# A change to a kernel

A Trainium2 kernel in raw Bass. Each change is traced through the code before it is run; then its result is given, and at the end why.

## The inputs

The reference program's inputs, by name, type and shape:

~~~text
L0_attn_x: float32 [4, 512, 128]
L0_attn_Wq: float32 [128, 128]
L0_attn_Wk: float32 [8, 128]
L0_attn_Wv: float32 [8, 128]
L0_attn_Wf: float32 [128, 128]
L0_attn_bf: float32 [128]
L0_ffn_gate_kernel: float32 [128, 16]
L0_ffn_gate_bias: float32 [16]
L0_ffn_w_gate: float32 [16, 128, 64]
L0_ffn_w_up: float32 [16, 128, 64]
L0_ffn_w_down: float32 [16, 64, 128]
L0_ffn_sw_gate: float32 [128, 128]
L0_ffn_sw_up: float32 [128, 128]
L0_ffn_sw_down: float32 [128, 128]
~~~

## The kernel

This version passes the check below. Parts that the changes do not touch are left out, as marked.

~~~python
from contextlib import ExitStack
import concourse.bass as bass
from concourse import mybir
ALU = mybir.AluOpType
ACT = mybir.ActivationFunctionType
AX = mybir.AxisListType
F32 = mybir.dt.float32
F32R = mybir.dt.float32r
P = 128
NB, SEQ, D = 4, 512, 128
NT = SEQ // P
E, M = 16, 64
CH = E * M // P + 1
NP2 = CH - 1
GROUPS, TOP_GROUPS, TOP_K, ROUTE_SCALE = 4, 2, 4, 2.5
# ... lines 16 to 22 stand in the diff
G4 = 4
NG = NB * G4
B32, B64 = SEQ // 32, SEQ // 64
W32, W64 = 96, 128
# ... lines 27 to 32 stand in the diff
PASS = NB * CH
SLOTS = PASS + DOWN_LAG
FFN1, ATTN, FFN2 = 0, 1, 2
# ... lines 36 to 65 stand in the diff
XA_STATS = {(FFN1, 22): 0, (FFN1, 30): 1, (ATTN, 1): 2, (ATTN, 5): 3}
XA_NORM = {(FFN1, 23): 0, (FFN1, 31): 1, (ATTN, 2): 2, (ATTN, 6): 3}
XA_COLUMNS = {(FFN1, 25): 0, (ATTN, 0): 1, (ATTN, 4): 2, (ATTN, 8): 3}
Q_PROJ = {(FFN1, 26): 0, (ATTN, 1): 1, (ATTN, 5): 2, (ATTN, 9): 3}
KV_PROJ = {(FFN1, 27): 0, (ATTN, 1): 1, (ATTN, 5): 2, (ATTN, 9): 3}
# ... lines 71 to 77 stand in the diff
    return max(0, DEEP - 1 - DOWN_LAG + (n + 1) // 2 - n)
def chunks(kind, s, lag):
    if kind == ATTN:
        return []
    first = PASS if kind == FFN2 else 0
    def slot(n):
        return n - first + lag + (extra(n) if lag and kind == FFN1 else 0)
# ... lines 85 to 91 stand in the diff
        def sb(name, shape, dt=F32):
            return ctx.enter_context(nc.sbuf_tensor(name, shape, dt))
        def ps(name, shape):
            return ctx.enter_context(nc.psum_tensor(name, shape, F32))
        def sem(name):
            return ctx.enter_context(nc.semaphore(name))
        X = sb("X", [P, NB, NT, D])
        wg_hi, wg_lo = sb("wg_hi", [P, CH * P], F32R), sb("wg_lo", [P, CH * P], F32R)
        wu_hi, wu_lo = sb("wu_hi", [P, CH * P], F32R), sb("wu_lo", [P, CH * P], F32R)
        wd_sb = sb("wd_sb", [P, CH * D])
        gk_raw = sb("gk_raw", [P, E])
        gk_parts = sb("gk_parts", [P, 2, E], F32R)
# ... lines 104 to 112 stand in the diff
        zeros = sb("zeros", [2 * PARTS, 2 * PAD])
        stats, mv = sb("stats", [P, NT, 6]), sb("mv", [P, NT, 2])
        var_eps, rstd, shift = sb("var_eps", [P, NT]), sb("rstd", [P, NT]), sb("shift", [P, NT])
        xn = sb("xn", [P, NT, D])
        xt_hi, xt_lo = sb("xt_hi", [P, 2, SEQ], F32R), sb("xt_lo", [P, 2, SEQ], F32R)
        r_exp, r_logit_lo, r_logit = sb("r_exp", [P, NT, E]), sb("r_logit_lo", [P, NT, E]), sb("r_logit", [P, NT, E])
        r_den, r_score, r_choice = sb("r_den", [P, NT, E]), sb("r_score", [P, NT, E]), sb("r_choice", [P, NT, E])
# ... lines 120 to 129 left out
        comb = sb("comb", [P, NT, 32])
        comb_t = sb("comb_t", [E, SEQ])
# ... lines 132 to 141 left out
        v_one = sb("v_one", [P, 2, B64, 32])
# ... lines 143 to 149 left out
        max_t = sb("max_t", [P, 2, 32])
        probs = sb("probs", [P, 2, 4, SEQ])
# ... lines 152 to 158 stand in the diff
        def ring_at(n):
            return raw[:, (n - RING) * SEQ:(n - RING + 1) * SEQ] if RING <= n < DEEP else ring[:, n % RING]
        pG, pU = ps("pG", [P, 2, SEQ]), ps("pU", [P, 2, SEQ])
        pY = ps("pY", [P, 2, SEQ])
        p0, p1 = ps("p0", [P, SEQ]), ps("p1", [P, SEQ])
        comb_dram = nc.dram_tensor("comb_dram", (2, E, SEQ), F32, kind="Internal").ap()
        q_dram = nc.dram_tensor("q_dram", (2, NH, PARTS, SEQ), F32, kind="Internal").ap()
# ... lines 166 to 170 left out
        x_in = [sem(f"x_in{b}") for b in range(NB)]
        wg_in, wu_in, wd_in = ([sem(f"{w}_in{i}") for i in range(3)] for w in ("wg", "wu", "wd"))
        ident_in_done, gk_in, route_in, attn_w_in, out_done = (
            sem(n) for n in ("ident_in_done", "gk_in", "route_in", "attn_w_in", "out_done"))
        rows_moved, rows_in, pads_in = sem("rows_moved"), sem("rows_in"), sem("pads_in")
        zeroed, diag_zeroed, pads_zeroed, v_zeroed, warm = (
            sem(n) for n in ("zeroed", "diag_zeroed", "pads_zeroed", "v_zeroed", "warm"))
# ... lines 178 to 184 stand in the diff
        logits_psum, logits_lo_done, logits_done = sem("logits_psum"), sem("logits_lo_done"), sem("logits_done")
        gate_exp_done, route_step = sem("gate_exp_done"), sem("route_step")
        comb_psum, comb_t_done, comb_stored = sem("comb_psum"), sem("comb_t_done"), sem("comb_stored")
        c_in = [sem(f"c_in{e}") for e in range(CRING)]
        g_psum, u_psum, silu_done, gu_done = sem("g_psum"), sem("u_psum"), sem("silu_done"), sem("gu_done")
        hid_done, down_done = sem("hid_done"), sem("down_done")
        y_copied, y_back, x_added = sem("y_copied"), sem("y_back"), sem("x_added")
        astats_done, amv_done, aeps_done, arstd_done, acentred_done, axn_done = (
            sem(n) for n in ("astats_done", "amv_done", "aeps_done", "arstd_done", "acentred_done", "axn_done"))
        xa_psum, xa_hi_done, xa_lo_done = sem("xa_psum"), sem("xa_hi_done"), sem("xa_lo_done")
        q_psum, q_hi_done, q_lo_done = sem("q_psum"), sem("q_hi_done"), sem("q_lo_done")
        kv_psum, k_hi_done, k_lo_done, v_cols_done, v_psum, v_done = (
            sem(n) for n in ("kv_psum", "k_hi_done", "k_lo_done", "v_cols_done", "v_psum", "v_done"))
        q_stored, k_stored = sem("q_stored"), sem("k_stored")
        q_stage_in, q_rep_done = sem("q_stage_in"), sem("q_rep_done")
        k_diag_in = [sem(f"k_diag_in{i}") for i in range(2)]
        q_t_in = [sem(f"q_t_in{i}") for i in range(2)]
        m_in = [sem(f"m_in{i}") for i in range(2)]
        k_t_in = [sem(f"k_t_in{i}") for i in range(G4)]
        s_psum, max_done, m_hi_done, m_lo_done, m_t_done = (
            sem(n) for n in ("s_psum", "max_done", "m_hi_done", "m_lo_done", "m_t_done"))
        st_psum, exp_done, pv_psum, o_copied, back_psum = (
            sem(n) for n in ("st_psum", "exp_done", "pv_psum", "o_copied", "back_psum"))
        o_inv_done, o_norm_done, ot_psum, ot_copied, attn_psum, attn_added = (
            sem(n) for n in ("o_inv_done", "o_norm_done", "ot_psum", "ot_copied", "attn_psum", "attn_added"))
        def wait(eng, s, n):
            if n > 0:
                eng.wait_ge(s, n)
# ... lines 213 to 216 left out
        def _(sp):
            x_t = x.rearrange("(u t p) d -> u p t d", p=P, t=NT)
            out_t = out.rearrange("(u t p) d -> u p t d", p=P, t=NT)
            sp.dma_start(X[:, 0], x_t[0]).then_inc(x_in[0], 16)
            sp.dma_start(gk_raw[:], gk).then_inc(gk_in, 16)
            sp.dma_start(ident[:], ident_in).then_inc(ident_in_done, 16)
            for i in range(3):
                sp.dma_start(third(wg_raw, i), third(wg, i)).then_inc(wg_in[i], 16)
                sp.dma_start(third(wu_raw, i), third(wu, i)).then_inc(wu_in[i], 16)
            sp.dma_start(gbias_sb[:], gbias).then_inc(route_in, 16)
            sp.dma_start(tri[:], tri_in).then_inc(route_in, 16)
            sp.dma_start(X[:, 1], x_t[1]).then_inc(x_in[1], 16)
            for i in range(3):
                sp.dma_start(third(wd_sb, i), third(wd, i)).then_inc(wd_in[i], 16)
            for b in (2, 3):
                sp.dma_start(X[:, b], x_t[b]).then_inc(x_in[b], 16)
            def combine_weights(r):
                sp.wait_ge(comb_t_done, r + 1)
                sp.dma_start(comb_dram[r % 2], comb_t[:]).then_inc(comb_stored, 16)
                sp.wait_ge(comb_stored, 16 * (r + 1))
                for e in range(NP2):
                    if r > 0:
                        sp.wait_ge(hid_done, hids(CH * (r - 1) + e))
                    sp.dma_start(c_all[:, e], comb_dram[r % 2, 2 * e:2 * e + 2].unsqueeze(0)
                                 .to_broadcast([M, 2, SEQ])).then_inc(c_in[e], 16)
            def store_q(a):
# ... lines 243 to 247 left out
                sp.dma_start(dst[:, 0:HD], q_hi[:].bitcast(F32)).then_inc(q_stored, 16)
                sp.dma_start(dst[:, HD:2 * HD], q_hi[:].bitcast(F32)).then_inc(q_stored, 16)
                sp.wait_ge(q_lo_done, a + 1)
                sp.dma_start(dst[:, 2 * HD:3 * HD], q_lo[:].bitcast(F32)).then_inc(q_stored, 16)
            def store_k(a):
                dst = k_dram[a % 2, :, PAD:PAD + SEQ]
                if a >= 2:
                    sp.wait_ge(k_t_in[G4 - 1], 16 * (a - 1))
                sp.wait_ge(k_hi_done, a + 1)
                sp.dma_start(dst[0:HD], k_hi[:].bitcast(F32)).then_inc(k_stored, 16)
                sp.dma_start(dst[2 * HD:3 * HD], k_hi[:].bitcast(F32)).then_inc(k_stored, 16)
                sp.wait_ge(k_lo_done, a + 1)
                sp.dma_start(dst[HD:2 * HD], k_lo[:].bitcast(F32)).then_inc(k_stored, 16)
            def load_k_diag(a, h):
                sp.wait_ge(k_stored, 48 * (a + 1))
                if a > 0:
                    sp.wait_ge(s_psum, 2 * (G4 * (a - 1) + 2 * h + 2))
# ... lines 265 to 268 left out
            def load_q_stage(a):
                sp.wait_ge(q_stored, 48 * (a + 1))
                wait(sp, q_rep_done, 2 * a)
                rows = q_dram[a % 2].rearrange("(c j) r t -> j r c t", j=4)
                for j in range(4):
                    sp.dma_start(q_stage[PARTS * j:PARTS * (j + 1)].bitcast(F32), rows[j]).then_inc(q_stage_in, 16)
# ... lines 275 to 281 left out
            def load_k_t(a, g):
                sp.wait_ge(k_stored, 48 * (a + 1))
                if a > 0:
                    sp.wait_ge(st_psum, 4 * (G4 * (a - 1) + g + 1))
                sp.dma_start(k_t[0:PARTS, 2 * g:2 * g + 2].bitcast(F32),
                             windows(k_dram[a % 2], P * g, 2, 64, W64)).then_inc(k_t_in[g], 16)
            def store_out(b):
                sp.wait_ge(x_added, NB + b + 1)
                sp.dma_start(out_t[b], X[:, b]).then_inc(out_done, 16)
# ... lines 291 to 298 stand in the diff
            sp.dma_start(mask32_dram, mask32_in).then_inc(rows_moved, 16)
            sp.wait_ge(rows_moved, 4 * 16)
            sp.wait_ge(pads_zeroed, 1)
            k_all = k_dram.rearrange("u r t -> (u r) t")
            sp.dma_start(windows(k_all, 0, 2, PAD + SEQ, PAD), zeros[:].rearrange("p (s k) -> p s k", s=2))\
                .then_inc(pads_in, 16)
            for kind, lo, hi in ((0, 0, 1), (1, 1, B64 - 1), (2, B64 - 1, B64)):
                sp.dma_start(k_t[PARTS:KQ, lo:hi].bitcast(F32),
                             krows_dram[:, kind:kind + 1].to_broadcast([KQ - PARTS, hi - lo, W64])).then_inc(rows_in, 16)
            for h in range(2):
                sp.dma_start(q_t[PARTS:KQ - 2, h].bitcast(F32).rearrange("p n (b q) -> p (n b) q", q=64),
                             qrows_dram.unsqueeze(1).to_broadcast([KQ - 2 - PARTS, 2 * NH, 64])).then_inc(rows_in, 16)
            sp.wait_ge(diag_zeroed, 1)
            sp.dma_start(q_rep[4 * PARTS:P].bitcast(F32).rearrange("p h b c q -> p (h b c) q"),
                         eye32_dram.unsqueeze(1).to_broadcast([32, 4 * B32, 32])).then_inc(rows_in, 16)
            for h in range(2):
                rows = k_diag[4 * PARTS:P, h].bitcast(F32).rearrange("p b j k -> p (b j) k")
# ... lines 316 to 365 left out
            for h in range(2):
                sp.wait_ge(x_added, UNITS + h)
                tiles = slice(h * NT // 2, (h + 1) * NT // 2)
                sp.dma_start(out_t[NB - 1][:, tiles], X[:, NB - 1, tiles]).then_inc(out_done, 16)
            sp.wait_ge(out_done, 16 * (NB + 1))
        @block.gpsimd
        def _(pool):
            pool.memset(half[:], -0.5).then_inc(zeroed, 1)
            pool.memset(r_masked[:], PICKED).then_inc(zeroed, 1)
            pool.memset(comb[:], 0.0).then_inc(zeroed, 1)
            def rstd_of(r):
                pool.wait_ge(eps_done, r + 1)
                wait(pool, xn_done, NT * r)
                pool.tensor_tensor(rstd[:], var_eps[:], half[:], ALU.pow).then_inc(rstd_done, 1)
            def normalize_attention(a):
                pool.wait_ge(aeps_done, a + 1)
                pool.tensor_tensor(arstd[:], avar_eps[:], half[:], ALU.pow).then_inc(arstd_done, 1)
                wait(pool, xa_psum, a)
                pool.tensor_tensor(axn[:], X[:, a], amv[:, :, 0:1].to_broadcast([P, NT, D]), ALU.subtract)\
                    .then_inc(acentred_done, 1)
                pool.wait_ge(acentred_done, a + 1)
                pool.tensor_tensor(axn[:], axn[:], arstd[:].unsqueeze(2).to_broadcast([P, NT, D]), ALU.mult)\
                    .then_inc(axn_done, 1)
            def hid(n):
                pool.wait_ge(gu_done, n + 1)
# ... lines 391 to 396 stand in the diff
                for part in range(2):
                    pool.dma_start(q_t[KQ - 2 + part:KQ - 1 + part, n % 2].bitcast(F32)
                                   .rearrange("p h t -> p (h t)").rearrange("p (r q) -> p r q", q=32),
                                   max_t[part:P:2, n % 2]).then_inc(m_in[n % 2], 16)
            def spread_q(a, h):
                pool.wait_ge(q_stage_in, 64 * (a + 1))
                if a > 0:
                    pool.wait_ge(s_psum, 2 * (G4 * (a - 1) + 2 * h + 2))
# ... lines 405 to 409 left out
            pool.memset(zeros[:], 0.0).then_inc(pads_zeroed, 1)
            pool.memset(k_diag[:].bitcast(F32), 0.0).then_inc(diag_zeroed, 1)
            pool.memset(v_one[:], 0.0).then_inc(zeroed, 1)
            pool.wait_ge(zeroed, 4)
            pool.memset(v_one[:, :, :, HD:HD + 1], 1.0).then_inc(zeroed, 1)
            for slot in TIMELINE:
                kind, t = slot
                if slot in X_STATS:
                    rstd_of(X_STATS[slot])
# ... lines 419 to 428 stand in the diff
        def _(act):
            def normalize(r):
                act.wait_ge(shift_done, r + 1)
                wait(act, xt_psum, r)
                for t in range(NT if r > 0 else NT // 2):
                    act.activation(xn[:, t], X[:, r % NB, t], ACT.Identity, bias=shift[:, t:t + 1],
                                   scale=rstd[:, t:t + 1]).then_inc(xn_done, 1)
            def columns_hi(r):
                act.wait_ge(xt_psum, r + 1)
                wait(act, u_psum, CH * (r - 1))
                act.activation(xt_hi[:, r % 2], p0[:], ACT.Copy).then_inc(xt_hi_done, 1)
            def logits_lo(r):
                act.wait_ge(logits_psum, r + 1)
                act.activation(r_logit_lo[:], p0[:, 0:NT * 2 * E].rearrange("p (t h e) -> p t h e", t=NT, h=2)
                               [:, :, 1, :], ACT.Copy).then_inc(logits_lo_done, 1)
            def gate_exp(r):
                act.wait_ge(logits_done, r + 1)
                act.activation(r_exp[:], r_logit[:], ACT.Exp, scale=-1.0).then_inc(gate_exp_done, 1)
# ... lines 447 to 453 stand in the diff
                    act.wait_ge(w_lo_dve, 6)
                elif n >= DEEP:
                    act.wait_ge(down_done, n - (DEEP if n < DEEP + RING else RING) + 1)
                act.activation(ring_at(n), pG[:, n % 2], ACT.Silu).then_inc(silu_done, 1)
            def copy_y(u):
                act.wait_ge(down_done, CH * (u + 1))
# ... lines 460 to 470 stand in the diff
                act.wait_ge(xa_psum, a + 1)
                wait(act, kv_psum, a)
                act.activation(xa_hi[:], p0[:], ACT.Copy).then_inc(xa_hi_done, 1)
            def q_high(a):
                act.wait_ge(q_psum, a + 1)
                wait(act, q_stored, 48 * a)
                act.activation(q_hi[:], p0[:], ACT.Copy).then_inc(q_hi_done, 1)
            def kv_high(a):
                act.wait_ge(kv_psum, a + 1)
                wait(act, k_stored, 48 * a)
                act.activation(k_hi[:], p0[0:HD, :], ACT.Copy).then_inc(k_hi_done, 1)
                wait(act, v_psum, a)
                act.activation(v_cols[32:64, PAD:PAD + SEQ], p0[32:64, :], ACT.Copy).then_inc(v_cols_done, 1)
            def exps(n, i):
                act.wait_ge(st_psum, 4 * n + i + 1)
                wait(act, pv_psum, n - 1)
                if n == 0 and i == 0:
                    act.wait_ge(down_done, DEEP)
                act.activation(probs[:, n % 2, i], pU[:, i % 2], ACT.Exp).then_inc(exp_done, 1)
            def copy_o(n):
                act.wait_ge(pv_psum, n + 1)
# ... lines 492 to 502 stand in the diff
                act.wait_ge(wg_in[i], 16)
                act.activation(third(wg_hi, i), third(wg_raw, i), ACT.Copy).then_inc(w_hi_done, 1)
                act.wait_ge(wu_in[i], 16)
                act.activation(third(wu_hi, i), third(wu_raw, i), ACT.Copy).then_inc(w_hi_done, 1)
# ... lines 507 to 514 left out
            for slot in TIMELINE:
# ... lines 516 to 526 left out
                if slot in X_COLUMNS:
                    columns_hi(X_COLUMNS[slot])
                if slot in LOGITS:
                    logits_lo(LOGITS[slot])
                    gate_exp(LOGITS[slot])
                if kind == ATTN and 0 <= t - 2 < NG:
                    exps(t - 2, 0)
# ... lines 534 to 544 stand in the diff
                    kv_high(KV_PROJ[slot])
                if slot in COMB:
                    combine_columns(COMB[slot])
            for h in range(2):
                cols = slice(h * SEQ // 2, (h + 1) * SEQ // 2)
                act.wait_ge(down_done, CH * UNITS)
                act.wait_ge(y_back, UNITS - 1)
                act.activation(y_sb[:, cols], pY[:, (UNITS - 1) % 2, cols], ACT.Copy).then_inc(y_copied, 1)
        @block.vector
        def _(dve):
            def layernorm(r):
# ... lines 556 to 562 stand in the diff
                wait(dve, shift_done, r)
                for t in range(NT):
                    dve.bn_aggr(mv[:, t], stats[:, t]).then_inc(mv_done, 1)
                dve.wait_ge(mv_done, NT * (r + 1))
                wait(dve, rstd_done, r)
                dve.tensor_scalar(var_eps[:], mv[:, :, 1], EPS, None, ALU.add).then_inc(eps_done, 1)
# ... lines 569 to 572 left out
            def attention_layernorm(a):
                dve.wait_ge(x_added, a + 1)
                for t in range(NT):
                    dve.bn_stats(astats[:, t], X[:, a, t]).then_inc(astats_done, 1)
                dve.wait_ge(astats_done, NT * (a + 1))
                wait(dve, axn_done, a)
                for t in range(NT):
                    dve.bn_aggr(amv[:, t], astats[:, t]).then_inc(amv_done, 1)
                dve.wait_ge(amv_done, NT * (a + 1))
                dve.tensor_scalar(avar_eps[:], amv[:, :, 1], EPS, None, ALU.add).then_inc(aeps_done, 1)
# ... lines 583 to 586 left out
            def sum_logits(r):
                dve.wait_ge(logits_lo_done, r + 1)
                dve.tensor_tensor(r_logit[:], p0[:, 0:NT * 2 * E].rearrange("p (t h e) -> p t h e", t=NT, h=2)
                                  [:, :, 0, :], r_logit_lo[:], ALU.add).then_inc(logits_done, 1)
            def route(run, k):
# ... lines 592 to 648 left out
                elif k == 21:
                    wait(dve, comb_psum, run)
# ... lines 651 to 657 left out
            def add_ffn(u):
                dve.wait_ge(y_back, u + 1)
                slab = X[:, u % NB].rearrange("p t d -> p (t d)")
                dve.scalar_tensor_tensor(slab, p1[:], 0.5, slab, ALU.mult, ALU.add).then_inc(x_added, 1)
            def attention_weights_lo():
                dve.wait_ge(attn_hi_done, 1)
# ... lines 664 to 672 stand in the diff
            def q_low(a):
                dve.wait_ge(q_hi_done, a + 1)
                dve.tensor_tensor(q_lo[:], p0[:], q_hi[:].bitcast(F32), ALU.subtract).then_inc(q_lo_done, 1)
            def k_low(a):
                dve.wait_ge(v_cols_done, a + 1)
                dve.tensor_tensor(k_lo[:], p0[0:HD, :], k_hi[:].bitcast(F32), ALU.subtract).then_inc(k_lo_done, 1)
            def v_rows(a):
                dve.wait_ge(v_psum, a + 1)
                wait(dve, pv_psum, G4 * (a - 1))
                dve.tensor_copy(v_one[:, a % 2, :, 0:HD], p0[:, 0:B64 * 32].rearrange("p (i d) -> p i d", d=32)
                                [:, :, 0:HD]).then_inc(v_done, 1)
            def negated_max(n, h):
                dve.wait_ge(s_psum, 2 * n + h + 1)
                wait(dve, m_lo_done, n)
# ... lines 687 to 689 left out
            def max_columns(n):
                dve.wait_ge(max_done, 2 * n + 2)
                wait(dve, m_t_done, n)
# ... lines 693 to 697 left out
                wait(dve, m_in[n % 2], 32 * (n // 2))
                dve.transpose(max_t[:, n % 2], max_parts[:].rearrange("p j b h -> p (j b h)")).then_inc(m_t_done, 1)
            def output_rows(n):
                back = pY[:, 1].rearrange("p (s r) -> p s r", r=32)
                dve.wait_ge(back_psum, n + 1)
                dve.reciprocal(o_inv[:], back[:, :, HD]).then_inc(o_inv_done, 1)
                dve.wait_ge(o_inv_done, n + 1)
# ... lines 705 to 714 stand in the diff
            layernorm(0)
            def weights_lo(i):
                dve.wait_ge(w_hi_done, 2 * i + 1)
                dve.tensor_tensor(third(wg_lo, i), third(wg_raw, i), third(wg_hi, i).bitcast(F32), ALU.subtract)\
                    .then_inc(w_lo_dve, 1)
                dve.wait_ge(w_hi_done, 2 * i + 2)
                dve.tensor_tensor(third(wu_lo, i), third(wu_raw, i), third(wu_hi, i).bitcast(F32), ALU.subtract)\
# ... lines 722 to 733 left out
            sum_logits(0)
            dve.wait_ge(zeroed, 3)
# ... lines 736 to 742 stand in the diff
                for n in chunks(kind, t, 0):
# ... lines 744 to 750 stand in the diff
                if slot in X_COLUMNS:
                    columns_lo(X_COLUMNS[slot])
                if slot in LOGITS:
# ... lines 754 to 760 stand in the diff
                if slot in XA_COLUMNS:
# ... lines 762 to 767 stand in the diff
                    negated_max(t, 1)
                    max_columns(t)
                if slot in KV_PROJ:
                    k_low(KV_PROJ[slot])
                if slot == (FFN1, 29):
# ... lines 773 to 780 stand in the diff
                dve.scalar_tensor_tensor(tiles, (p0, p1)[h][:, 0:SEQ // 2], 0.5, tiles, ALU.mult, ALU.add)\
                    .then_inc(x_added, 1)
        @block.tensor
        def _(pe):
            def three(dst, w_hi, w_lo, x_hi, x_lo):
                pe.matmul(dst, w_hi, x_hi, start=True, stop=False)
                pe.matmul(dst, w_lo, x_hi, start=False, stop=False)
                return pe.matmul(dst, w_hi, x_lo, start=False, stop=True)
# ... lines 789 to 797 stand in the diff
                    ins = pe.transpose(p0[:, P * t:P * (t + 1)], xn[:, t], ident[:])
                ins.then_inc(xt_psum, 1)
            def logits(r):
                pe.wait_ge(xt_hi_done, r + 1)
                pe.wait_ge(xt_lo_done, r + 1)
                for t in range(NT):
                    tok = slice(P * t, P * (t + 1))
                    dst = p0[:, 2 * E * t:2 * E * (t + 1)]
# ... lines 806 to 809 left out
            def combine_to_columns(r):
                pe.wait_ge(route_step, ROUTE_STEPS * (r + 1))
# ... lines 812 to 824 stand in the diff
                if e == 0:
                    pe.wait_ge(xt_hi_done, u + 1)
# ... lines 827 to 829 left out
                if n == PASS:
                    pe.wait_ge(max_done, 2 * NG)
                wait(pe, silu_done, n - 1)
# ... lines 833 to 835 left out
            def up(n):
# ... lines 837 to 839 left out
                if n == PASS:
                    pe.wait_ge(exp_done, 4 * NG)
                wait(pe, gu_done, n - 1)
# ... lines 843 to 845 left out
            def down(n):
# ... lines 847 to 849 left out
                if e == 0:
                    wait(pe, y_copied, u - 1)
                    if u == 4:
                        pe.wait_ge(o_copied, NG)
                    if u == 5:
                        pe.wait_ge(o_norm_done, NG)
# ... lines 856 to 861 left out
            def y_to_rows(u):
                pe.wait_ge(y_copied, u + 1)
                if u == 0:
                    pe.wait_ge(comb_t_done, 3)
                elif u in (1, 3):
                    pe.wait_ge(x_added, u)
                else:
                    pe.wait_ge(comb_t_done, u + 2)
                for t in range(NT):
                    cols = slice(P * t, P * (t + 1))
                    ins = pe.transpose(p1[:, cols], y_sb[:, cols], ident[:])
                ins.then_inc(y_back, 1)
            def attention_to_columns(a):
# ... lines 875 to 884 stand in the diff
            def q_proj(a):
                if a == 0:
# ... lines 887 to 889 left out
                three(p0[:], wq_hi[:], wq_lo[:], xa_hi[:], xa_lo[:]).then_inc(q_psum, 1)
            def kv_proj(a):
                pe.wait_ge(q_lo_done, a + 1)
                three(p0[:], wkv_hi[:], wkv_lo[:], xa_hi[:], xa_lo[:]).then_inc(kv_psum, 1)
# ... lines 894 to 902 left out
            def scores(n, h):
                a, g = divmod(n, G4)
                wait(pe, max_done, 2 * n + h)
# ... lines 906 to 917 left out
            def key_scores(n, i):
                a, g = divmod(n, G4)
                b, heads = divmod(i, 2)
# ... lines 921 to 924 left out
                if n == 0 and i == 0:
                    pe.wait_ge(gu_done, PASS)
# ... lines 927 to 946 stand in the diff
                if n == 0:
                    pe.wait_ge(y_copied, 4)
                for c in range(4):
                    ins = pe.transpose(pY[:, 1, P * c:P * (c + 1)], o_raw[:, P * c:P * (c + 1)], ident[:])
                ins.then_inc(back_psum, 1)
            def output_to_columns(n):
# ... lines 953 to 984 stand in the diff
            pe.wait_ge(ident_in_done, 16)
# ... lines 986 to 988 left out
            for slot in TIMELINE:
# ... lines 990 to 1001 left out
                if slot in COMB and kind != ATTN:
                    combine_to_columns(COMB[slot])
# ... lines 1004 to 1008 left out
                    down(n)
# ... lines 1010 to 1021 stand in the diff
                if slot in KV_PROJ:
                    kv_proj(KV_PROJ[slot])
                if kind == ATTN and 0 <= t - 4 < NG:
                    output_to_columns(t - 4)
                if slot in COMB and kind == ATTN:
# ... lines 1027 to 1034 stand in the diff
                pe.wait_ge(y_copied, UNITS + h)
                for t in range(NT // 2):
                    cols = slice(h * SEQ // 2 + P * t, h * SEQ // 2 + P * (t + 1))
                    ins = pe.transpose((p0, p1)[h][:, P * t:P * (t + 1)], y_sb[:, cols], ident[:])
                ins.then_inc(y_back, 1)
def kernel(**inputs):
# ... lines 1041 to 1043 left out
    def a(name):
        return np.asarray(inputs[name])
    def put(z):
        return np.ascontiguousarray(z)
    wg = np.concatenate([a("L0_ffn_w_gate").reshape(NP2, 2, D, M).transpose(2, 0, 3, 1).reshape(D, E * M),
                         a("L0_ffn_sw_gate")], 1)
    wu = np.concatenate([a("L0_ffn_w_up").reshape(NP2, 2, D, M).transpose(2, 0, 3, 1).reshape(D, E * M),
                         a("L0_ffn_sw_up")], 1)
    wd = np.concatenate([a("L0_ffn_w_down").reshape(NP2, 2, M, D).transpose(0, 2, 1, 3).reshape(NP2, P, D),
                         a("L0_ffn_sw_down")[None]], 0).transpose(1, 0, 2)
# ... lines 1054 to 1061 stand in the diff
        ok = (np.abs(q - k) <= WINDOW) & (k >= first_key) & (k < limit)
        return np.where(ok, 0.0, MASKED).astype(np.float32)
    mask32 = np.stack([band(32, W32, 0, W32), band(32, W32, -W32, W32), band(32, W32, -W32, 32)], 1)
    krows = np.zeros((KQ - PARTS, 3, W64), np.float32)
    krows[HD:HD + 64] = np.stack([band(64, W64, 0, W64), band(64, W64, -W64, W64), band(64, W64, -W64, 64)], 1)
# ... lines 1067 to 1080 stand in the diff
    nc = bacc.Bacc("TRN2", target_bir_lowering=False, num_devices=1)
    args = [nc.dram_tensor(n, z.shape, mybir.dt.from_np(z.dtype), kind="ExternalInput").ap()
            for n, z in arrays.items()]
    out = nc.dram_tensor("out", (NB * SEQ, D), F32, kind="ExternalOutput").ap()
    macaron(nc, *args, out)
    r = run_bass_kernel_spmd(nc, [arrays], core_ids=[0])
    return r.results[0]["out"].reshape(NB, SEQ, D)
~~~

## The check

Each version is built for the chip and then run in the instruction-level simulator with its race detector on. The run must end, and the outputs must be finite and agree with the reference within bounds. A version can fail by a data race, a semaphore race, a deadlock, NaN or inf, wrong values, a read of memory that it has not written, or a refusal by the build. The simulator fills memory that was never written with NaN and refuses most reads of bytes that still belong to an earlier tile.

## Change 1, to the kernel above

~~~diff
--- before.py
+++ after.py
@@ -16,7 +16,6 @@
 HD, WINDOW = 8, 32
 NH = D // HD
 EPS = 1e-5
-BR = P // 2 + 1
 UNITS = 2 * NB
 PICKED = -1e30
 MASKED = -2.0 ** 100
@@ -27,6 +26,7 @@
 PAD = 32
 KROW = SEQ + 2 * PAD
 PARTS = 3 * HD
+NQ = 4
 KQ = 98
 HID_LAG, DOWN_LAG = 3, 5
 RING, DEEP, CRING = 8, 16, 8
@@ -36,30 +36,31 @@
 def timeline():
     order = [(FFN1, s) for s in range(PASS)]
     late = [(FFN1, s) for s in range(PASS, SLOTS)]
-    for t in range(NG + 3):
+    for t in range(NG + 2):
         order.append((ATTN, t))
         order += late[2 * t:2 * t + 2]
-    order += [(FFN2, 0), (ATTN, NG + 3)]
-    order += [(FFN2, s) for s in range(1, SLOTS)]
+    for t in range(3):
+        order += [(FFN2, t), (ATTN, NG + 2 + t)]
+    order += [(FFN2, s) for s in range(3, SLOTS)]
     return order
 TIMELINE = timeline()
 X_STATS = {(FFN1, 3): 1, (FFN1, 12): 2, (FFN1, 16): 3, (ATTN, 9): 4, (ATTN, 14): 5, (FFN2, 7): 6, (FFN2, 16): 7}
 X_SHIFT = {(FFN1, 4): 1, (FFN1, 13): 2, (FFN1, 17): 3, (ATTN, 10): 4, (ATTN, 15): 5, (FFN2, 8): 6, (FFN2, 17): 7}
-X_NORM = {(FFN1, 5): 1, (FFN1, 14): 2, (FFN1, 18): 3, (ATTN, 11): 4, (ATTN, 16): 5, (FFN2, 9): 6, (FFN2, 18): 7}
-X_COLUMNS = {(FFN1, 6): 1, (FFN1, 15): 2, (FFN1, 19): 3, (ATTN, 12): 4, (FFN2, 1): 5, (FFN2, 10): 6, (FFN2, 19): 7}
-LOGITS = {(FFN1, 7): 1, (FFN1, 16): 2, (FFN1, 20): 3, (ATTN, 13): 4, (FFN2, 2): 5, (FFN2, 11): 6, (FFN2, 20): 7}
+X_NORM = {(FFN1, 5): 1, (FFN1, 14): 2, (FFN1, 18): 3, (ATTN, 10): 4, (ATTN, 16): 5, (FFN2, 9): 6, (FFN2, 18): 7}
+X_COLUMNS = {(FFN1, 6): 1, (FFN1, 15): 2, (FFN1, 19): 3, (ATTN, 11): 4, (FFN2, 1): 5, (FFN2, 10): 6, (FFN2, 19): 7}
+LOGITS = {(FFN1, 7): 1, (FFN1, 16): 2, (FFN1, 20): 3, (ATTN, 12): 4, (FFN2, 2): 5, (FFN2, 11): 6, (FFN2, 20): 7}
 ROUTE_STEPS = 21
 ROUTE = {(FFN1, 0): (0, 0, 3), (FFN1, 1): (0, 3, 6), (FFN1, 2): (0, 6, 9), (FFN1, 4): (0, 9, 12),
          (FFN1, 5): (0, 12, 14), (FFN1, 6): (0, 14, 17), (FFN1, 7): (0, 17, 19), (FFN1, 8): (0, 19, 21),
          (FFN1, 9): (1, 0, 3), (FFN1, 10): (1, 3, 6), (FFN1, 11): (1, 6, 9), (FFN1, 13): (1, 9, 14),
          (FFN1, 14): (1, 14, 18), (FFN1, 15): (1, 18, 21),
          (FFN1, 17): (2, 0, 7), (FFN1, 18): (2, 7, 14), (FFN1, 19): (2, 14, 21),
-         (ATTN, 14): (4, 0, 7), (ATTN, 15): (4, 7, 14), (ATTN, 16): (4, 14, 21)}
+         (ATTN, 13): (4, 0, 7), (ATTN, 14): (4, 7, 14), (ATTN, 15): (4, 14, 21)}
 for _kind, _first, _runs in ((FFN1, 21, (3,)), (FFN2, 3, (5, 6, 7))):
     for _j, _r in enumerate(_runs):
         for _i, (_a, _b) in enumerate(((0, 4), (4, 8), (8, 12), (12, 16), (16, 21))):
             ROUTE[(_kind, _first + CH * _j + _i)] = (_r, _a, _b)
-COMB = {(FFN1, 8): 0, (FFN1, 16): 1, (FFN1, 20): 2, (FFN1, 26): 3, (ATTN, 17): 4, (FFN2, 8): 5, (FFN2, 17): 6,
+COMB = {(FFN1, 8): 0, (FFN1, 16): 1, (FFN1, 20): 2, (FFN1, 26): 3, (ATTN, 16): 4, (FFN2, 8): 5, (FFN2, 17): 6,
         (FFN2, 26): 7}
 Y_COPY = {(FFN1, 20): 0, (FFN1, 24): 1, (FFN1, 33): 2, (ATTN, 3): 3, (FFN2, 15): 4, (FFN2, 24): 5, (FFN2, 33): 6}
 Y_ROWS = {(FFN1, 21): 0, (FFN1, 25): 1, (FFN1, 34): 2, (ATTN, 3): 3, (FFN2, 16): 4, (FFN2, 25): 5, (FFN2, 34): 6}
@@ -71,7 +72,7 @@
 V_ROWS = {(FFN1, 29): 0, (ATTN, 2): 1, (ATTN, 6): 2, (ATTN, 10): 3}
 Q_SPREAD = {(FFN1, 34): (0, 0), (FFN1, 35): (0, 1), (ATTN, 3): (1, 0), (ATTN, 4): (1, 1), (ATTN, 7): (2, 0),
             (ATTN, 8): (2, 1), (ATTN, 11): (3, 0), (ATTN, 12): (3, 1)}
-PROJECT = {(ATTN, 7): 0, (ATTN, 11): 1, (ATTN, 15): 2, (ATTN, 19): 3}
+BIAS = {(FFN1, 33): 0, (ATTN, 1): 1, (ATTN, 5): 2, (ATTN, 9): 3}
 def hids(n):
     return sum(1 for m in range(n + 1) if m % CH < NP2)
 def extra(n):
@@ -85,7 +86,7 @@
     return [n for n in range(first, first + PASS) if slot(n) == s]
 def windows(row, start, count, step, width):
     return bass.AP(tensor=row.tensor, offset=row.offset + start, ap=[list(row.ap[0]), [step, count], [1, width]])
-def macaron(nc, x, wg, wu, wd, gk, gbias, wq, wkv, wf, bias_in, ones_in, ident_in, tri_in, mask32_in, qrows_in,
+def macaron(nc, x, wg, wu, wd, gk, gbias, wq, wkv, wf, bias_in, ident_in, tri_in, mask32_in, qrows_in,
             krows_in, out):
     ctx = ExitStack()
     with ctx:
@@ -104,9 +105,8 @@
         gbias_sb = sb("gbias_sb", [P, E])
         wq_hi, wq_lo = sb("wq_hi", [P, D], F32R), sb("wq_lo", [P, D], F32R)
         wkv_hi, wkv_lo = sb("wkv_hi", [P, P], F32R), sb("wkv_lo", [P, P], F32R)
-        wf_sb = sb("wf_sb", [P, 2, D])
-        bias_raw, bias_parts = sb("bias_raw", [BR, D]), sb("bias_parts", [BR, D], F32R)
-        ones_raw, ones_rows = sb("ones_raw", [BR, P]), sb("ones_rows", [BR, P], F32R)
+        wf_sb = sb("wf_sb", [P, D])
+        bias_sb = sb("bias_sb", [P, D])
         ident = sb("ident", [P, P])
         tri = sb("tri", [P, GROUPS, GROUPS])
         half = sb("half", [P, NT])
@@ -152,7 +152,7 @@
         o_raw = sb("o_raw", [P, SEQ])
         o_inv = sb("o_inv", [P, 16])
         o_norm = sb("o_norm", [P, 16, HD])
-        o_t = sb("o_t", [P, G4, P])
+        o_t = sb("o_t", [P, NQ, P])
         raw = probs[:].rearrange("p a b t -> p (a b t)")
         wg_raw, wu_raw = (raw[:, i * CH * P:(i + 1) * CH * P] for i in range(2))
         wq_raw, wkv_raw, wq_scaled = (o_raw[:, i * P:(i + 1) * P] for i in range(3))
@@ -178,7 +178,7 @@
         gk_hi_done, gk_lo_done = sem("gk_hi_done"), sem("gk_lo_done")
         w_hi_done, w_lo_dve = sem("w_hi_done"), sem("w_lo_dve")
         wq_scaled_done, attn_hi_done, attn_lo_done = sem("wq_scaled_done"), sem("attn_hi_done"), sem("attn_lo_done")
-        bias_hi_done, bias_lo_done = sem("bias_hi_done"), sem("bias_lo_done")
+        bias_added = sem("bias_added")
         stats_done, mv_done, eps_done, rstd_done, shift_done, xn_done = (
             sem(n) for n in ("stats_done", "mv_done", "eps_done", "rstd_done", "shift_done", "xn_done"))
         xt_psum, xt_hi_done, xt_lo_done = sem("xt_psum"), sem("xt_hi_done"), sem("xt_lo_done")
@@ -291,8 +291,7 @@
             sp.dma_start(wq_raw, wq).then_inc(attn_w_in, 16)
             sp.dma_start(wkv_raw, wkv).then_inc(attn_w_in, 16)
             sp.dma_start(wf_sb[:], wf).then_inc(attn_w_in, 16)
-            sp.dma_start(bias_raw[:], bias_in).then_inc(attn_w_in, 16)
-            sp.dma_start(ones_raw[:], ones_in).then_inc(attn_w_in, 16)
+            sp.dma_start(bias_sb[:], bias_in).then_inc(attn_w_in, 16)
             sp.dma_start(krows_dram, krows_in).then_inc(rows_moved, 16)
             sp.dma_start(qrows_dram, qrows_in).then_inc(rows_moved, 16)
             sp.dma_start(eye32_dram, ident_in[0:32, 0:32]).then_inc(rows_moved, 16)
@@ -391,6 +390,11 @@
                 pool.wait_ge(c_in[n % CH], 16 * (n // CH + 1))
                 pool.tensor_tensor(ring_at(n), ring_at(n), c_all[:, n % CH], ALU.mult)\
                     .then_inc(hid_done, 1)
+            def add_bias(a):
+                pool.wait_ge(axn_done, a + 1)
+                pool.wait_ge(attn_w_in, 4 * 16)
+                pool.tensor_tensor(X[:, a], X[:, a], bias_sb[:].unsqueeze(1).to_broadcast([P, NT, D]), ALU.add)\
+                    .then_inc(bias_added, 1)
             def max_rows(n):
                 pool.wait_ge(m_t_done, n + 1)
                 wait(pool, st_psum, 4 * (n - 1))
@@ -419,10 +423,12 @@
                 for n in chunks(kind, t, HID_LAG):
                     if n % CH < NP2:
                         hid(n)
+                if kind == ATTN and 1 <= t <= NG:
+                    max_rows(t - 1)
                 if slot in XA_NORM:
                     normalize_attention(XA_NORM[slot])
-                if kind == ATTN and 1 <= t <= NG:
-                    max_rows(t - 1)
+                if slot in BIAS:
+                    add_bias(BIAS[slot])
                 if slot in Q_SPREAD:
                     spread_q(*Q_SPREAD[slot])
         @block.scalar
@@ -447,7 +453,7 @@
             def combine_columns(r):
                 act.wait_ge(comb_psum, r + 1)
                 wait(act, comb_stored, 16 * r)
-                act.activation(comb_t[:], p1[0:E, :], ACT.Copy).then_inc(comb_t_done, 1)
+                act.activation(comb_t[:], (p0 if r == NB else p1)[0:E, :], ACT.Copy).then_inc(comb_t_done, 1)
             def silu(n):
                 act.wait_ge(g_psum, n + 1)
                 if n == RING:
@@ -460,11 +466,9 @@
                 wait(act, y_back, u)
                 act.activation(y_sb[:], pY[:, u % 2], ACT.Copy).then_inc(y_copied, 1)
             def attention_weights():
-                act.wait_ge(attn_w_in, 5 * 16)
+                act.wait_ge(attn_w_in, 4 * 16)
                 act.mul(wq_scaled, wq_raw, float(HD) ** -0.5).then_inc(wq_scaled_done, 1)
                 act.activation(wkv_hi[:], wkv_raw, ACT.Copy).then_inc(attn_hi_done, 1)
-                act.activation(bias_parts[:], bias_raw[:], ACT.Copy).then_inc(bias_hi_done, 1)
-                act.activation(ones_rows[:], ones_raw[:], ACT.Copy).then_inc(bias_hi_done, 1)
                 act.wait_ge(wq_scaled_done, 1)
                 act.activation(wq_hi[:], wq_scaled, ACT.Copy).then_inc(attn_hi_done, 1)
             def attention_columns(a):
@@ -492,11 +496,12 @@
                 if n == 0:
                     act.wait_ge(attn_lo_done, 2)
                 wait(act, back_psum, n)
-                act.activation(o_raw[:], pY[:, 0], ACT.Copy).then_inc(o_copied, 1)
+                act.activation(o_raw[:].rearrange("p (h b q) -> p b h q", b=2, q=64),
+                               pY[:, 0].rearrange("p (b h q) -> p b h q", b=2, q=64), ACT.Copy).then_inc(o_copied, 1)
             def output_columns(n):
                 act.wait_ge(ot_psum, n + 1)
-                wait(act, attn_psum, n // G4)
-                act.activation(o_t[:, n % G4], p1[:, 0:P], ACT.Copy).then_inc(ot_copied, 1)
+                wait(act, attn_psum, n - NQ + 1)
+                act.activation(o_t[:, n % NQ], p1[:, 0:P], ACT.Copy).then_inc(ot_copied, 1)
             act.wait_ge(gk_in, 16)
             act.activation(gk_parts[:, 0], gk_raw[:], ACT.Copy).then_inc(gk_hi_done, 1)
             def weights_hi(i):
@@ -534,11 +539,11 @@
                     exps(t - 2, 1)
                 if slot in Q_PROJ:
                     q_high(Q_PROJ[slot])
-                if kind == ATTN and 0 <= t - 3 < NG:
-                    copy_o(t - 3)
                 if kind == ATTN and 0 <= t - 2 < NG:
                     exps(t - 2, 2)
                     exps(t - 2, 3)
+                if kind == ATTN and 0 <= t - 3 < NG:
+                    copy_o(t - 3)
                 if kind == ATTN and 0 <= t - 4 < NG:
                     output_columns(t - 4)
                 if slot in KV_PROJ:
@@ -556,7 +561,7 @@
                 if r < NB:
                     dve.wait_ge(x_in[r], 16)
                 else:
-                    dve.wait_ge(attn_added, r - NB + 1)
+                    dve.wait_ge(attn_added, G4 * (r - NB + 1))
                 for t in range(NT):
                     dve.bn_stats(stats[:, t], X[:, r % NB, t]).then_inc(stats_done, 1)
                 dve.wait_ge(stats_done, NT * (r + 1))
@@ -664,9 +669,6 @@
                 dve.tensor_tensor(wkv_lo[:], wkv_raw, wkv_hi[:].bitcast(F32), ALU.subtract).then_inc(attn_lo_done, 1)
                 dve.wait_ge(attn_hi_done, 2)
                 dve.tensor_tensor(wq_lo[:], wq_scaled, wq_hi[:].bitcast(F32), ALU.subtract).then_inc(attn_lo_done, 1)
-                dve.wait_ge(bias_hi_done, 1)
-                dve.tensor_tensor(bias_parts[BR - 1:BR, :], bias_raw[BR - 1:BR, :],
-                                  bias_parts[BR - 1:BR, :].bitcast(F32), ALU.subtract).then_inc(bias_lo_done, 1)
             def attention_columns_lo(a):
                 dve.wait_ge(xa_hi_done, a + 1)
                 dve.tensor_tensor(xa_lo[:], p0[:], xa_hi[:].bitcast(F32), ALU.subtract).then_inc(xa_lo_done, 1)
@@ -705,10 +707,11 @@
                 wait(dve, ot_psum, n)
                 dve.tensor_tensor(o_norm[:], back[:, :, 0:HD], o_inv[:].unsqueeze(2).to_broadcast([P, 16, HD]),
                                   ALU.mult).then_inc(o_norm_done, 1)
-            def add_attention(a):
-                slab = X[:, a].rearrange("p t d -> p (t d)")
-                dve.wait_ge(attn_psum, a + 1)
-                dve.tensor_tensor(slab, p0[:], slab, ALU.add).then_inc(attn_added, 1)
+            def add_attention(n):
+                a, g = divmod(n, G4)
+                dve.wait_ge(attn_psum, n + 1)
+                dve.wait_ge(bias_added, a + 1)
+                dve.tensor_tensor(X[:, a, g], p1[:, P:2 * P], X[:, a, g], ALU.add).then_inc(attn_added, 1)
             dve.memset(ring[:, 0], 0.0).then_inc(warm, 1)
             dve.memset(v_cols[32:64, 0:PAD], 0.0).then_inc(v_zeroed, 1)
             dve.memset(v_cols[32:64, PAD + SEQ:KROW], 0.0).then_inc(v_zeroed, 1)
@@ -736,7 +739,7 @@
             dve.wait_ge(route_in, 32)
             for slot in TIMELINE:
                 kind, t = slot
-                if slot in ROUTE:
+                if slot in ROUTE and kind != ATTN:
                     r, lo, hi = ROUTE[slot]
                     for k in range(lo + 1, hi + 1):
                         route(r, k)
@@ -744,7 +747,7 @@
                     gu(n)
                 if kind == ATTN and t < NG:
                     negated_max(t, 0)
-                if slot in X_STATS:
+                if slot in X_STATS and kind != ATTN:
                     layernorm(X_STATS[slot])
                 if slot in X_SHIFT:
                     shift_of(X_SHIFT[slot])
@@ -754,7 +757,7 @@
                     sum_logits(LOGITS[slot])
                 if slot == (FFN1, 18):
                     attention_weights_lo()
-                if slot in XA_STATS:
+                if slot in XA_STATS and kind != ATTN:
                     attention_layernorm(XA_STATS[slot])
                 if slot in Y_ROWS:
                     add_ffn(Y_ROWS[slot])
@@ -762,6 +765,8 @@
                     attention_columns_lo(XA_COLUMNS[slot])
                 if slot in Q_PROJ:
                     q_low(Q_PROJ[slot])
+                if kind == ATTN and 0 <= t - 5 < NG:
+                    add_attention(t - 5)
                 if kind == ATTN and 0 <= t - 4 < NG:
                     output_rows(t - 4)
                 if kind == ATTN and t < NG:
@@ -773,8 +778,15 @@
                     dve.wait_ge(zeroed, 5)
                 if slot in V_ROWS:
                     v_rows(V_ROWS[slot])
-                if slot in PROJECT:
-                    add_attention(PROJECT[slot])
+                if kind == ATTN:
+                    if slot in X_STATS:
+                        layernorm(X_STATS[slot])
+                    if slot in XA_STATS:
+                        attention_layernorm(XA_STATS[slot])
+                    if slot in ROUTE:
+                        r, lo, hi = ROUTE[slot]
+                        for k in range(lo + 1, hi + 1):
+                            route(r, k)
             for h in range(2):
                 tiles = X[:, NB - 1, h * NT // 2:(h + 1) * NT // 2].rearrange("p t d -> p (t d)")
                 dve.wait_ge(y_back, UNITS + h)
@@ -789,9 +801,9 @@
             def columns(r):
                 pe.wait_ge(xn_done, NT * (r + 1))
                 if r == 4:
-                    pe.wait_ge(attn_added, 2)
+                    pe.wait_ge(v_done, NB)
                 elif r == 5:
-                    pe.wait_ge(attn_added, 4)
+                    pe.wait_ge(comb_t_done, 5)
                 else:
                     wait(pe, logits_done, r)
                 for t in range(NT):
@@ -812,13 +824,13 @@
                 if r in (1, 2):
                     pe.wait_ge(comb_t_done, r)
                 elif r == 4:
-                    pe.wait_ge(ot_copied, 14)
+                    pe.wait_ge(logits_done, 5)
                 elif r == 5:
-                    pe.wait_ge(ot_copied, NG)
+                    pe.wait_ge(attn_added, NG)
                 else:
                     wait(pe, x_added, r - 1)
                 for t in range(NT):
-                    ins = pe.transpose(p1[0:32, P * t:P * (t + 1)], comb[:, t], ident[:])
+                    ins = pe.transpose((p0 if r == NB else p1)[0:32, P * t:P * (t + 1)], comb[:, t], ident[:])
                 ins.then_inc(comb_psum, 1)
             def gate(n):
                 u, e = divmod(n, CH)
@@ -875,10 +887,8 @@
                 pe.wait_ge(axn_done, a + 1)
                 if a == 0:
                     pe.wait_ge(logits_done, NB)
-                elif a < 3:
+                else:
                     pe.wait_ge(v_done, a)
-                else:
-                    pe.wait_ge(attn_added, 1)
                 for t in range(NT):
                     ins = pe.transpose(p0[:, P * t:P * (t + 1)], axn[:, t], ident[:])
                 ins.then_inc(xa_psum, 1)
@@ -927,20 +937,21 @@
                 wait(pe, exp_done, 4 * n + i - 1)
                 pe.matmul(pU[:, i % 2], k_t[:, 2 * g + b], q_t[:, n % 2, 8 * heads:8 * heads + 8, 64 * b:64 * (b + 1)],
                           start=True, stop=True).then_inc(st_psum, 1)
-            def weighted_values(n):
+            def weighted_values(n, b):
                 a, g = divmod(n, G4)
-                pe.wait_ge(exp_done, 4 * n + 4)
-                wait(pe, o_copied, n)
-                if n == 0:
-                    pe.wait_ge(y_copied, 3)
-                if g == 0:
-                    pe.wait_ge(v_done, a + 1)
-                for b in range(2):
-                    for j in range(4):
-                        ins = pe.matmul(pY[32 * j:32 * j + 32, 0, 256 * b:256 * (b + 1)], v_one[:, a % 2, 2 * g + b],
-                                        probs[:, n % 2, 2 * b + j // 2, 256 * (j % 2):256 * (j % 2 + 1)],
-                                        start=True, stop=True)
-                ins.then_inc(pv_psum, 1)
+                if b == 0:
+                    pe.wait_ge(exp_done, 4 * n + 4)
+                    wait(pe, o_copied, n)
+                    if n == 0:
+                        pe.wait_ge(y_copied, 3)
+                    if g == 0:
+                        pe.wait_ge(v_done, a + 1)
+                for j in range(4):
+                    ins = pe.matmul(pY[32 * j:32 * j + 32, 0, 256 * b:256 * (b + 1)], v_one[:, a % 2, 2 * g + b],
+                                    probs[:, n % 2, 2 * b + j // 2, 256 * (j % 2):256 * (j % 2 + 1)],
+                                    start=True, stop=True)
+                if b == 1:
+                    ins.then_inc(pv_psum, 1)
             def output_to_rows(n):
                 pe.wait_ge(o_copied, n + 1)
                 wait(pe, o_norm_done, n)
@@ -953,32 +964,11 @@
                 pe.wait_ge(o_norm_done, n + 1)
                 if n == 0:
                     pe.wait_ge(x_added, 4)
-                elif n == 14:
-                    pe.wait_ge(comb_t_done, 5)
-                else:
-                    pe.wait_ge(ot_copied, n)
+                wait(pe, attn_added, n)
                 pe.transpose(p1[:, 0:P], o_norm[:].rearrange("p s d -> p (s d)"), ident[:]).then_inc(ot_psum, 1)
-            def project(a):
-                pe.wait_ge(ot_copied, G4 * (a + 1))
-                if a == 0:
-                    pe.wait_ge(v_done, 3)
-                    pe.wait_ge(bias_hi_done, 2)
-                    pe.wait_ge(bias_lo_done, 1)
-                elif a == 1:
-                    pe.wait_ge(v_done, 4)
-                elif a == 2:
-                    pe.wait_ge(logits_done, 5)
-                else:
-                    pe.wait_ge(attn_added, 3)
-                pe.matmul(p0[:].rearrange("p (t d) -> p t d", d=D), ones_rows[:],
-                          bias_parts[:].unsqueeze(1).to_broadcast([BR, NT, D]), start=True, stop=False)
-                for g in range(G4):
-                    for i in range(2):
-                        for b in range(2):
-                            rows = slice(64 * b, 64 * (b + 1))
-                            ins = pe.matmul(p0[rows, P * g:P * (g + 1)], o_t[rows, g, 64 * i:64 * (i + 1)],
-                                            wf_sb[rows, i], start=False, stop=g == G4 - 1 and i == 1)
-                ins.then_inc(attn_psum, 1)
+            def project(n):
+                pe.wait_ge(ot_copied, n + 1)
+                pe.matmul(p1[:, P:2 * P], o_t[:, n % NQ], wf_sb[:], start=True, stop=True).then_inc(attn_psum, 1)
             pe.wait_ge(warm, 1)
             for _ in range(4):
                 pe.matmul(pY[:, 1], ring[:, 0, 0:P], ring[:, 0], start=True, stop=True)
@@ -1010,12 +1000,16 @@
                 if kind == ATTN and 0 <= t - 2 < NG:
                     key_scores(t - 2, 0)
                     key_scores(t - 2, 1)
+                if kind == ATTN and 0 <= t - 5 < NG:
+                    project(t - 5)
                 if kind == ATTN and 0 <= t - 4 < NG:
                     output_to_rows(t - 4)
+                if kind == ATTN and 0 <= t - 3 < NG:
+                    weighted_values(t - 3, 0)
                 if kind == ATTN and t < NG:
                     scores(t, 1)
                 if kind == ATTN and 0 <= t - 3 < NG:
-                    weighted_values(t - 3)
+                    weighted_values(t - 3, 1)
                 if kind == ATTN and 0 <= t - 2 < NG:
                     key_scores(t - 2, 2)
                     key_scores(t - 2, 3)
@@ -1027,8 +1021,6 @@
                     combine_to_columns(COMB[slot])
                 if slot in V_ROWS:
                     v_to_rows(V_ROWS[slot])
-                if slot in PROJECT:
-                    project(PROJECT[slot])
             pe.wait_ge(logits_done, UNITS)
             pe.wait_ge(x_added, UNITS - 1)
             for h in range(2):
@@ -1054,8 +1046,7 @@
     wkv = np.zeros((D, P), np.float32)
     wkv[:, 0:HD] = a("L0_attn_Wk").T
     wkv[:, 32:32 + HD] = a("L0_attn_Wv").T
-    wf = a("L0_attn_Wf").T.reshape(4, 2, 2, HD, D).transpose(1, 0, 3, 2, 4).reshape(P // 2, 2, D)
-    wf = np.concatenate([wf, wf], 0)
+    wf = a("L0_attn_Wf").T.reshape(4, 4, HD, D).transpose(1, 0, 2, 3).reshape(D, D)
     def band(queries, width, first_key, limit):
         q = np.arange(queries)[:, None]
         k = np.arange(width)[None, :] - WINDOW
@@ -1067,14 +1058,12 @@
     krows[HD + 64:] = 1.0
     qrows = np.zeros((KQ - 2 - PARTS, 64), np.float32)
     qrows[HD:] = np.eye(64)
-    ones = np.zeros((BR, P), np.float32)
-    ones[[0, BR - 1]] = 1.0
     tri = np.broadcast_to(np.tril(np.ones((GROUPS, GROUPS), np.float32), -1), (P, GROUPS, GROUPS))
     arrays = {
         "x": put(a("L0_attn_x").reshape(NB * SEQ, D)), "wg": put(wg), "wu": put(wu), "wd": put(wd.reshape(P, CH * D)),
         "gk": put(a("L0_ffn_gate_kernel")), "gbias": put(np.broadcast_to(a("L0_ffn_gate_bias"), (P, E))),
         "wq": put(a("L0_attn_Wq").T), "wkv": wkv, "wf": put(wf),
-        "bias_in": put(np.broadcast_to(a("L0_attn_bf"), (BR, D))), "ones_in": ones,
+        "bias_in": put(np.broadcast_to(a("L0_attn_bf"), (P, D))),
         "ident_in": np.eye(P, dtype=np.float32), "tri_in": put(tri), "mask32_in": put(mask32), "qrows_in": qrows,
         "krows_in": krows,
     }
~~~

### Trace

1. Hunks in order.
- Constants: `BR` goes, `NQ = 4` comes.
- Timeline: ATTN 18, 19, 20 interleave with FFN2 0, 1, 2. X_NORM, X_COLUMNS, LOGITS, ROUTE and COMB for run 4 move one slot earlier. `BIAS` replaces `PROJECT`.
- Buffers: `wf_sb` is [P, D], `bias_sb` is new, the bias/ones parts go, `o_t` has NQ slots. Semaphore `bias_added` replaces two.
- SP: one DMA fewer on `attn_w_in`.
- Pool: `add_bias` is new, `max_rows` runs before normalization.
- ACT: combine 4 reads p0; `copy_o` permutes and runs later; `output_columns` has a new wait.
- DVE: per-group `add_attention` on p1[:, P:2P]; ATTN layernorms and routes go to the slot end.
- PE: p0/p1 waits change, `weighted_values` is split, `project` is per group.
- Host: `wf` order, bias shape, no ones.

2. Attention layout. In `weighted_values`, pY[32j+d, 256b+64h+q] holds head 4j+h, since `probs[..., 2b + j//2, 256*(j%2):...]` gives four heads per j. `copy_o` writes with `"p (h b q) -> p b h q"`, so o_raw column is 128h+64b+q. The transpose of chunk c=h puts token 64b+q on partitions and 128h+32j+d in the free dimension. `back` with r=32 has s=4h+j. The `o_norm` row order is therefore (h, j, d). Host `wf`: heads 4j+h reshape to (j, h, HD, D), `transpose(1, 0, 2, 3)` gives (h, j, d). They agree. The matmul `o_t[:, n % NQ]` (K=128, M=128 tokens) by `wf_sb[:]` (N=128) gives token rows for tile g, which is what `X[:, a, g]` holds. Both operands are F32 in SBUF, output F32 in PSUM.

3. Is bank p1 free of collisions among PE, ACT and DVE? The Trainium skill's PSUM page counts any two engines in one bank and quadrant as a collision, even on disjoint columns. For n: the transpose into cols 0:P waits `wait(pe, attn_added, n)`, so DVE's read for n-1 is over; ACT reads after `ot_psum`; `project(n)` waits `ot_copied, n + 1`; DVE reads after `attn_psum`. This is a strict chain. n=0: waits `x_added, 4`, so `add_ffn(3)` has read p1. n=15: combine 5 waits `attn_added, NG`. `y_to_rows(4)` waits `comb_t_done, 6`. Combine 4 has left p1 for p0. Start flags: each project is a single start/stop matmul, so cleared bits hurt nothing.

4. Is p0 ordered now that `project` has gone? `attention_to_columns(a)` waits `v_done, a`; v_rows is the last reader of the preceding chain, since `k_low` is on the same DVE earlier and waits `v_cols_done`. `columns(4)` at slot 11 waits `v_done, 4`, from slot 10. `combine_to_columns(4)` waits `logits_done, 5`; that follows ACT's `logits_lo_done`, so both readers are done. `columns(5)` waits `comb_t_done, 5`, ACT's read of p0. The selection `(p0 if r == NB else p1)` is identical on PE and ACT.

5. Does `add_bias` race on X[:, a]? It waits `axn_done, a + 1`; the subtract that reads X has `acentred_done` waited before the multiply. DVE's bn_stats and add_ffn precede `aeps_done`, which Pool waited for. `add_attention` waits `bias_added, a + 1`. Later readers: layernorm(r) waits `attn_added, G4 * (r - NB + 1)`: 4 for r=4, 16 for r=7. The bias lands after the attention statistics and normalized input are taken, so the sum is x + bias + attention, as the residual needs.

6. DMA count: wq, wkv, wf, bias are 4 × 16 = 64, matched by `4 * 16` on ACT and on Pool; every wait takes the total. PE reads `wf_sb` without its own wait, but `ot_copied` comes from ACT, which already waited in `attention_weights`. Argument order in `arrays` and the `macaron` signature both drop ones, leaving bias_in then ident_in.

7. `o_t` reuse: `output_columns(n)` waits `attn_psum, n - 3`, meaning project(n-4) finished. n=4 needs 1: right slot. o_raw reuse: `copy_o(n)` waits `back_psum, n`. At n=0 `attn_lo_done, 2` protects the aliased raw weights.

8. Split `weighted_values`: b=0 takes all the waits, b=1 alone increments `pv_psum`. The Trainium skill's TensorE page says matmuls complete in program order, so the last increment covers both halves. `scores(t, 1)` between them uses another bank by its `s_psum`/pG waits; its body is partly left out.

9. Could ATTN slot t lock? PE: key_scores 0,1; project(t-5) needs output_columns(t-5), ACT slot t-1. output_to_rows(t-4) needs copy_o(t-4), ACT slot t-1, and output_rows(t-5), DVE slot t-1. wv(t-3) needs exps of slot t-1. ACT: exps 2, 3 need key_scores 2, 3, which need only exps 0, 1, 2 and come after wv; copy_o(t-3) then needs back_psum t-3, from this slot's output_to_rows. DVE: add_attention(t-5) needs project above, then output_rows(t-4); output_to_columns(t-4) comes last on PE and finds attn_added = t-4. No cycle. t=20: project(15) and add(15) run, closing attn_added at 16.

10. Layernorms at the slot end: layernorm(4) at ATTN 9 needs attn_added 4, from add(3) in slot 8. Pool's `rstd_of(4)` at slot 9 stalls until it, ahead of max_rows(8). DVE's slot 9 max_columns needs m_in from max_rows(7), Pool slot 8. PE's slot 9 key_scores(7) needs the same. So the stall ends. shift_of(4) follows in slot 10; ACT normalize(4), also slot 10, waits for it, and only negated_max(10, 0) stands before it on DVE. layernorm(5) at 14 needs 8, met at slot 12. XA statistics 2 and 3 end slots 1 and 5, while Pool normalizes at 2 and 6; axn_done 2 and 3 were already given.

11. Route 4 occupies slots 13 to 15 after logits at 12; combine at 16 waits route_step 105. The interiors of `route` are left out, but their order is unchanged. Gate and up for n=36 at FFN2 0 wait `max_done` 32 and `exp_done` 64, both supplied by slots 15 and 17. Down begins at FFN2 5, after ATTN 20.

12. Names: no printed line still uses `ones_rows`, `bias_parts`, `bias_hi_done` or `PROJECT`. Pool's add has SBUF operands only. DVE's add has one PSUM input.

13. Nothing stays open. The riskiest new access is p1 shared by transpose and projection columns; `wait(pe, attn_added, n)` and `pe.wait_ge(ot_copied, n + 1)` close it. The forecast is a pass, with remaining risk in the omitted issue positions on ACT and PE.

Verdict before the run: it passes the check (chance of passing: 86 in 100).

### Result

The version passed the check.

## Why change 1 passed

A near version failed with a data race:

~~~text
PsumBankConflict: PSUM bank conflict (core 0): DVE READ(p1) and the earlier Activation READ(p1) both use PSUM bank 7, partitions 0-31, and nothing orders them: the earlier instruction is Activation instruction #119 and engine DVE is only synchronized with Activation instructions through #115.
Prior Instruction I-1080 : ACT Activation wait:S[ot_psum]>=3 out=[dt.float32@o_t_set+256:[[512, 128], [1, 128]]] in=[dt.float32@p1_set:[[512, 128], [1, 128]], 0, 1, 0] func=ActivationFunctionType.Copy  update:S[ot_copied]++1
[cut]
~~~

From that version to this one:

~~~diff
--- before.py
+++ after.py
@@ -502,5 +502,5 @@
                 act.wait_ge(ot_psum, n + 1)
                 wait(act, attn_psum, n - NQ + 1)
-                act.activation(o_t[:, n % NQ], p1[:, P * (n % 2):P * (n % 2 + 1)], ACT.Copy).then_inc(ot_copied, 1)
+                act.activation(o_t[:, n % NQ], p1[:, 0:P], ACT.Copy).then_inc(ot_copied, 1)
             act.wait_ge(gk_in, 16)
             act.activation(gk_parts[:, 0], gk_raw[:], ACT.Copy).then_inc(gk_hi_done, 1)
@@ -712,6 +712,5 @@
                 dve.wait_ge(attn_psum, n + 1)
                 dve.wait_ge(bias_added, a + 1)
-                dve.tensor_tensor(X[:, a, g], p1[:, P * (2 + n % 2):P * (3 + n % 2)], X[:, a, g], ALU.add)\
-                    .then_inc(attn_added, 1)
+                dve.tensor_tensor(X[:, a, g], p1[:, P:2 * P], X[:, a, g], ALU.add).then_inc(attn_added, 1)
             dve.memset(ring[:, 0], 0.0).then_inc(warm, 1)
             dve.memset(v_cols[32:64, 0:PAD], 0.0).then_inc(v_zeroed, 1)
@@ -767,4 +766,6 @@
                 if slot in Q_PROJ:
                     q_low(Q_PROJ[slot])
+                if kind == ATTN and 0 <= t - 5 < NG:
+                    add_attention(t - 5)
                 if kind == ATTN and 0 <= t - 4 < NG:
                     output_rows(t - 4)
@@ -778,6 +779,4 @@
                 if slot in V_ROWS:
                     v_rows(V_ROWS[slot])
-                if kind == ATTN and 0 <= t - 5 < NG:
-                    add_attention(t - 5)
                 if kind == ATTN:
                     if slot in X_STATS:
@@ -966,12 +965,9 @@
                 if n == 0:
                     pe.wait_ge(x_added, 4)
-                wait(pe, ot_copied, n - 1)
-                pe.transpose(p1[:, P * (n % 2):P * (n % 2 + 1)], o_norm[:].rearrange("p s d -> p (s d)"), ident[:])\
-                    .then_inc(ot_psum, 1)
+                wait(pe, attn_added, n)
+                pe.transpose(p1[:, 0:P], o_norm[:].rearrange("p s d -> p (s d)"), ident[:]).then_inc(ot_psum, 1)
             def project(n):
                 pe.wait_ge(ot_copied, n + 1)
-                wait(pe, attn_added, n - 1)
-                pe.matmul(p1[:, P * (2 + n % 2):P * (3 + n % 2)], o_t[:, n % NQ], wf_sb[:], start=True, stop=True)\
-                    .then_inc(attn_psum, 1)
+                pe.matmul(p1[:, P:2 * P], o_t[:, n % NQ], wf_sb[:], start=True, stop=True).then_inc(attn_psum, 1)
             pe.wait_ge(warm, 1)
             for _ in range(4):
@@ -1005,4 +1001,6 @@
                     key_scores(t - 2, 0)
                     key_scores(t - 2, 1)
+                if kind == ATTN and 0 <= t - 5 < NG:
+                    project(t - 5)
                 if kind == ATTN and 0 <= t - 4 < NG:
                     output_to_rows(t - 4)
@@ -1018,6 +1016,4 @@
                 if slot in KV_PROJ:
                     kv_proj(KV_PROJ[slot])
-                if kind == ATTN and 0 <= t - 5 < NG:
-                    project(t - 5)
                 if kind == ATTN and 0 <= t - 4 < NG:
                     output_to_columns(t - 4)
~~~

The easiest place to break is PSUM bank p1, which now holds both the transposed group in `p1[:, 0:P]` and the projection in `p1[:, P:2 * P]`. Three engines use it: PE writes both, ACT copies the first, DVE reads the second. Disjoint columns do not help; the PSUM page of the Trainium skill counts two engines in one bank and quadrant, reads included.

In this version `wait(pe, attn_added, n)` holds the transpose for n until DVE has added n-1. `project(n)` waits `ot_copied, n + 1`, and DVE waits `attn_psum, n + 1`. So at any time one engine is in the bank.

The near version alternated four column blocks and let the transpose wait only `ot_copied, n - 1`. Group n's transpose and ACT's copy could then run while DVE still added group n-1. The message shows this: an ACT read waiting `ot_psum` >= 3 (the copy for n=2) and a DVE read of p1, both in bank 7, with nothing ordering them. DVE's add is likely that of n=1: its `attn_psum` wait covers only the copies through n=1. `project` stood ahead of the next transpose on PE in both versions. The stricter wait needs `add_attention` ahead of `v_rows` on DVE: `v_rows` waits `v_psum`, and PE issues `v_to_rows` only after that transpose.

The trace in hindsight. The forecast was right. Step 3 decided it: it asked about the shared bank and closed it with the same chain that the near version lacks. Recounted, n=0 needs no earlier add, n=1 needs `attn_added` 1, n=15 needs 15, and combine 5 needs NG = 16. Step 9 shows the stricter wait can be met: in slot t, `project(t-5)` and its add come before `output_to_columns(t-4)`, giving `attn_added` = t-4. Two details of step 9 are false but harmless. By `wait(pe, exp_done, 4 * n + i - 1)`, `key_scores` 2 and 3 need only exps 0 and 1, not 2. `output_to_columns` is not last on PE: in slots 6 and 10 `v_to_rows` follows it, which is safe because DVE now adds before `v_rows`. In step 8 the wait printed in `scores` is on `max_done`, not on `s_psum`. Step 8 leaned on the omitted body of `scores`, step 11 on the interior of `route`; the simulator pass settles both for the checker, but the chip was not run.

To carry over. When a change puts two engines' PSUM regions into one bank, check that each engine's access waits for the other's last one, including read against read; separate columns are no protection.
